# A change to a kernel

A Trainium2 kernel in Tile for eight cores. Each change is traced through the code before it is run; then its result is given, and at the end why.

## The inputs

From the reference program:

~~~python
kernel_name = 'mk_adj_resnorm_d4_adj_r2_f84c0d'
~~~

The reference program's inputs, by name, type and shape, before any split over the cores:

~~~text
x: bfloat16 [4096, 128]
adj: bfloat16 [4096, 4096]
L0_gnn_w_global: bfloat16 [1]
L0_gnn_w_local: bfloat16 [4096]
L0_gnn_W_agg: bfloat16 [128, 128]
L1_gnn_H_v: bfloat16 [128, 1]
L2_gnn_W1: bfloat16 [128, 16]
L2_gnn_W2: bfloat16 [16, 128, 128]
L2_gnn_b: bfloat16 [16, 128]
L3_gnn_W: bfloat16 [128, 128]
L3_gnn_b: bfloat16 [128]
~~~

## The kernel

This version passes the check below.

~~~python
import concourse.bass as bass
from concourse import mybir
from concourse.masks import make_identity
AF = mybir.ActivationFunctionType
OP = mybir.AluOpType
AX = mybir.AxisListType
ET = mybir.EngineType
BF = mybir.dt.bfloat16
F32 = mybir.dt.float32
I32 = mybir.dt.int32
EPS = 1e-5
RING = ("core_a", "core_b", "hbm")
SUM_LO, SUM_HI = 0.007, 8000.0
POOL_MUL = ((0, 2, 4), (5, 6, 7))
SPLIT_Z = (0, 1, 2, 3, 4)
GATHER = "R p q f -> S p R q f"
def input_shard_spec():
    return {"adj": (RING, None), "L0_gnn_w_local": (RING,)}
def kernel(tc, ins, outs):
    nc = tc.nc
    pid = nc.sync.partition_id()
    with tc.sbuf_pool(name="const", bufs=1) as cp, tc.sbuf_pool(name="work", bufs=1) as wk, \
            tc.psum_pool(name="psum", bufs=1) as pp:
        with tc.manual_schedule():
            body(tc, nc, pid, ins, outs, cp, wk, pp)
def body(tc, nc, pid, ins, outs, cp, wk, pp):
    x, adj, out = ins["x"], ins["adj"], outs[0]
    act, dve, pool, pe, sp = nc.scalar, nc.vector, nc.gpsimd, nc.tensor, nc.sync
    A = cp.tile([128, 8, 4, 512], BF, name="A")
    AT = cp.tile([128, 32, 512], BF, name="AT")
    MK = cp.tile([128, 2, 32, 256], BF, name="MK")
    ZE = cp.tile([128, 2, 32, 256], BF, name="ZE")
    xs = cp.tile([128, 16, 2, 128], BF, name="xs")
    xo = cp.tile([128, 4, 128], BF, name="xo")
    sc_all = cp.tile([128, 2, 8, 2], F32, name="sc_all")
    x1_all = cp.tile([128, 2, 8, 2, 129], BF, name="x1_all")
    z_all = cp.tile([128, 2, 8, 2, 129], BF, name="z_all")
    def as_rows(t):
        return t[:].rearrange("p h r q f -> p (h r q f)")[:, 0:4096].rearrange(
            "p (h r q f) -> p h r q f", h=2, r=8, q=2)
    x3_all, o_all = as_rows(x1_all), as_rows(z_all)
    scf32 = ZE[:, 1].rearrange("p t i -> p (t i)").bitcast(F32)
    base = scf32[:, 2048:2560].rearrange("p (b f) -> p b f", b=4)
    sB = scf32[:, 2560:3072]
    wagg = cp.tile([128, 128], BF, name="wagg")
    w1 = cp.tile([128, 16], BF, name="w1")
    w2 = cp.tile([128, 16, 128], BF, name="w2")
    b2 = cp.tile([16, 128], BF, name="b2")
    w3 = cp.tile([128, 128], BF, name="w3")
    hb = cp.tile([128, 128], BF, name="hb")
    b3 = cp.tile([128, 128], BF, name="b3")
    wl = cp.tile([128, 4], BF, name="wl")
    wg = cp.tile([128, 1], BF, name="wg")
    def bank(i, shape, dt, name):
        return pp.tile(shape, dt, name=name, tag=f"b{i}")
    def blocks(h):
        return (2 * h, 2 * h + 1)
    def cols(h):
        return slice(256 * h, 256 * h + 256)
    xr = x.rearrange("(u p q) f -> p u q f", u=16, q=2)
    ar = adj.rearrange("(h p q) j -> p h q j", h=2, q=2)
    def load_a(r, c0=0, c1=512):
        for h in range(2):
            eng = act if h and r == 0 else sp
            eng.dma_start(out=A[:, r, 2 * h:2 * h + 2, c0:c1], in_=ar[:, h, :, 512 * r + c0:512 * r + c1])
    def load_x(u0, u1):
        sp.dma_start(out=xs[:, u0:u1], in_=xr[:, u0:u1])
    load_a(0, 0, 256)
    load_a(0, 256, 512)
    act.preload_act_table_set("natural_log_exp_and_others")
    load_a(1)
    load_x(0, 4)
    sp.dma_start(out=wl[:].rearrange("p (h q) -> p h q", h=2),
                 in_=ins["L0_gnn_w_local"].rearrange("(h p q) -> p h q", h=2, q=2))
    sp.dma_start(out=wg[:], in_=ins["L0_gnn_w_global"][:].partition_broadcast(128))
    load_a(2)
    load_x(4, 8)
    load_a(3)
    load_x(8, 12)
    load_a(4)
    load_x(12, 16)
    load_a(5)
    load_a(6)
    load_a(7)
    sp.dma_start(out=xo[:].rearrange("p (h q) f -> p h q f", h=2),
                 in_=x[bass.ds(pid * 512, 512), :].rearrange("(h p q) f -> p h q f", h=2, q=2))
    sp.dma_start(out=wagg[:], in_=ins["L0_gnn_W_agg"][:, :])
    sp.dma_start(out=hb[:], in_=ins["L1_gnn_H_v"][:, :].rearrange("f o -> (o f)").partition_broadcast(128))
    sp.dma_start(out=w3[:], in_=ins["L3_gnn_W"][:, :])
    sp.dma_start(out=w1[:], in_=ins["L2_gnn_W1"][:, :])
    sp.dma_start(out=b2[:], in_=ins["L2_gnn_b"][:, :])
    sp.dma_start(out=b3[:], in_=ins["L3_gnn_b"][:].partition_broadcast(128))
    sp.dma_start(out=w2[:], in_=ins["L2_gnn_W2"].rearrange("k c f -> c k f"))
    idb = cp.tile([128, 128], BF, name="idb")
    idf = cp.tile([128, 128], F32, name="idf")
    ones = cp.tile([128, 128], F32, name="ones")
    ones_b = cp.tile([128, 1], BF, name="ones_b")
    epst = cp.tile([128, 1], F32, name="epst")
    x1b = wk.tile([128, 4, 129], BF, name="x1b")
    zb = wk.tile([128, 4, 129], BF, name="zb")
    dve.memset(ZE[:, 0, 0:2], 0.0)
    dve.memset(ones[:], 1.0)
    dve.memset(epst[:], EPS)
    make_identity(nc, idb[:])
    make_identity(nc, idf[:])
    pool.memset(ones_b[:], 1.0)
    pool.memset(x1b[:, :, 128:129], 1.0)
    pool.memset(zb[:, :, 128:129], 1.0)
    def keep_clock(n, i, src):
        warm = bank(i, [128, 512], F32, "warm")
        for _ in range(n):
            pe.matmul(warm[:], lhsT=src[:, 0:128], rhs=src, start=True, stop=True)
    keep_clock(5, 1, ZE[:, 0, 0:2, :].rearrange("p t i -> p (t i)"))
    with tc.collective(replica_groups=[list(range(8))], sems=10,
                       shared_outs=[sc_all[:], x1_all[:], z_all[:]]) as cc:
        sems = iter(cc.sems)
        def send(dst, src, pat=GATHER):
            sem = next(sems)
            inc = cc.remote_dma_broadcast_einops(dst, src, remote_sem=sem, repeat=pat)
            return lambda: cc.wait_inc(sem, inc, acquire=[dst])
        def ln_stats(y, bs, name):
            n = len(bs)
            st = wk.tile([128, n, 6], F32, name=name + "st")
            mv = wk.tile([128, n, 2], F32, name=name + "mv")
            rs = wk.tile([128, n], F32, name=name + "rs")
            nm = wk.tile([128, n], F32, name=name + "nm")
            for i, b in enumerate(bs):
                dve.bn_stats(st[:, i], y[:, b])
            for i in range(n):
                dve.bn_aggr(mv[:, i], st[:, i])
            return mv, rs, nm
        def ln_rstd(mv, rs):
            act.activation(rs[:], mv[:, :, 1], AF.Ln, bias=epst[:, 0:1])
            act.activation(rs[:], rs[:], AF.Exp, scale=-0.5)
        def ln_shift(mv, rs, nm):
            dve.scalar_tensor_tensor(nm[:], mv[:, :, 0], -1.0, rs[:], OP.mult, OP.mult)
        def ln_apply(dst, y, bs, rs, nm, engines):
            for i, b in enumerate(bs):
                e = engines[i]
                if e == "a":
                    act.activation(dst(b), y[:, b], AF.Identity, scale=rs[:, i:i + 1], bias=nm[:, i:i + 1])
                else:
                    eng = dve if e == "v" else pool
                    eng.tensor_scalar(dst(b), y[:, b], rs[:, i:i + 1], nm[:, i:i + 1], OP.mult, OP.add)
        sg = wk.tile([128, 5], F32, name="sg")
        s = wk.tile([128, 4], F32, name="s")
        s2 = wk.tile([128, 4], F32, name="s2")
        hc = wk.tile([128, 128], F32, name="hc")
        hm = wk.tile([128, 1], F32, name="hm")
        gb = wk.tile([128, 512], BF, name="gb")
        w3T = wk.tile([128, 128], BF, name="w3T")
        y = wk.tile([128, 4, 128], F32, name="y")
        g_ps = bank(0, [128, 512], F32, "g_ps")
        def slots(u):
            t = 16 * (u % 2) + 2 * (u // 2)
            return slice(t, t + 2)
        def transposes(u):
            p = bank(4 + u % 4, [128, 2, 4, 128], BF, "tp")
            p = [p, bank(2, [128, 2, 4, 128], BF, "tp")] if u == 15 else [p, p]
            for q in range(2):
                for b in range(4):
                    pe.transpose(p[q][:, q, b, :], A[:, u // 2, b, 256 * (u % 2) + q:256 * (u % 2) + 256:2], idb[:])
            dst = AT[:, slots(u)].rearrange("p k (b i) -> p k b i", b=4)
            if u < 15:
                act.copy(dst, p[0][:])
            else:
                act.copy(dst[:, 0], p[0][:, 0])
                dve.tensor_copy(dst[:, 1], p[1][:, 1])
        def layer0(u):
            for q in range(2):
                pe.matmul(g_ps[:], lhsT=xs[:, u, q, :], rhs=AT[:, slots(u)][:, q, :],
                          start=(u == 0 and q == 0), stop=(u == 15 and q == 1))
        def mask(u, eng=dve):
            grp = slots(u).start // 4
            for h in range(2):
                mk, at = MK[:, h, slots(u)], AT[:, slots(u), cols(h)]
                if grp in POOL_MUL[h]:
                    eng.tensor_scalar(mk, at, 0.0, None, OP.not_equal)
                else:
                    eng.tensor_scalar(mk, at, 0.0, -1.0, OP.is_equal, OP.mult)
        for u in range(16):
            if u == 15:
                mask(13)
            transposes(u)
            if u >= 2:
                layer0(u - 2)
            if 2 <= u <= 14:
                mask(u - 2)
            if u == 5:
                dve.tensor_scalar(sg[:, 0:4], wl[:], -1.0, 87.0, OP.mult, OP.min)
                dve.tensor_scalar(sg[:, 4:5], wg[:], -1.0, 87.0, OP.mult, OP.min)
            if u == 7:
                act.activation(sg[:], sg[:], AF.Exp)
            if u == 8:
                dve.tensor_scalar(sg[:], sg[:], 1.0, None, OP.add)
                dve.reciprocal(sg[:], sg[:])
                dve.tensor_scalar(s[:], sg[:, 0:4], sg[:, 4:5], None, OP.mult)
                dve.tensor_scalar(s2[:], s[:], -1.0, 2.0, OP.mult, OP.add)
            if u == 10:
                ps = bank(1, [128, 512], F32, "ps")
                for b in range(4):
                    pe.transpose(ps[:, 128 * b:128 * b + 128], s[:, b:b + 1].to_broadcast([128, 128]), idf[:])
            if u == 11:
                act.copy(sB, ps[:])
        for b in range(4):
            pool.tensor_scalar(base[:, b], xo[:, b], s2[:, b:b + 1], 0.0, OP.mult, OP.add)
        layer0(14)
        layer0(15)
        mask(14, pool)
        x1f = wk.tile([128, 4, 128], F32, name="x1f")
        sco = wk.tile([128, 4], F32, name="sco")
        junk = wk.tile([128, 4, 128], BF, name="junk")
        sraw = wk.tile([128, 4], F32, name="sraw")
        pa = [bank(1 + h, [128, 2, 128], F32, f"pa{h}") for h in range(2)]
        scf = sc_all[:].rearrange("p h r q -> p (h r q)")
        def gate(h):
            dve.tensor_tensor(gb[:, cols(h)], g_ps[:, cols(h)], sB[:, cols(h)], OP.mult)
            for q in range(2):
                b = 2 * h + q
                pe.matmul(pa[h][:, q], lhsT=gb[:, b * 128:(b + 1) * 128], rhs=wagg[:],
                          start=(q == 0), stop=True, skip_group_check=True)
        def stats0(h):
            dve.scalar_tensor_tensor(y[:, 2 * h:2 * h + 2], pa[h][:], 0.0, base[:, 2 * h:2 * h + 2], OP.max, OP.add)
            return ln_stats(y, blocks(h), f"l0{h}")
        def scores(h, mv, rs):
            ln_rstd(mv, rs)
            for b in blocks(h):
                dve.tensor_tensor_reduce(junk[:, b], y[:, b], hc[:], 1.0, 0.0, OP.mult, OP.add, sraw[:, b:b + 1])
            dve.tensor_tensor(sco[:, 2 * h:2 * h + 2], sraw[:, 2 * h:2 * h + 2], rs[:], OP.mult)
            return send(sc_all[:, h], sco[:, 2 * h:2 * h + 2], "R p q -> S p R q")
        def rows1(h, mv, rs, nm, engines):
            ln_shift(mv, rs, nm)
            ln_apply(lambda b: x1b[:, b, 0:128], y, blocks(h), rs, nm, engines)
            return send(x1_all[:, h], x1b[:, 2 * h:2 * h + 2])
        def logits(h, g):
            for t in range(4 * g, 4 * g + 4):
                at = AT[:, t].rearrange("p (h i) -> p h i", h=2)
                if g in SPLIT_Z:
                    dve.tensor_scalar(ZE[:, h, t], at[:, h], scf[:, t:t + 1], 60.0, OP.mult, OP.min)
                elif h == 0:
                    dve.tensor_scalar(ZE[:, :, t], at, scf[:, t:t + 1], 60.0, OP.mult, OP.min)
        def exps(h, g):
            ze = ZE[:, h, 4 * g:4 * g + 4]
            act.activation(ze, ze, AF.Exp)
        def mul_mask(h, g):
            ze = ZE[:, h, 4 * g:4 * g + 4]
            pool.tensor_tensor(ze, ze, MK[:, h, 4 * g:4 * g + 4], OP.mult)
        gate(0)
        gate(1)
        dve.tensor_reduce(hm[:], hb[:], AX.X, OP.add)
        dve.tensor_scalar(hm[:], hm[:], 1.0 / 128, None, OP.mult)
        dve.tensor_scalar(hc[:], hb[:], hm[:, 0:1], None, OP.subtract)
        tw = bank(3, [128, 128], BF, "tw")
        pe.transpose(tw[:], w3[:], idb[:])
        act.copy(w3T[:], tw[:])
        keep_clock(21, 4, AT[:, 0, :])
        l0 = ln0 = stats0(0)
        w_sc = [scores(0, *ln0[:2])]
        w_x1 = [rows1(0, *ln0, "va")]
        w_sc[0]()
        l1 = ln1 = stats0(1)
        logits(0, 0)
        exps(0, 0)
        logits(0, 1)
        w_sc.append(scores(1, *ln1[:2]))
        exps(0, 1)
        w_x1.append(rows1(1, *ln1, "vp"))
        w_x1[0]()
        w_sc[1]()
        w_x1[1]()
        x2b = wk.tile([128, 4, 128], BF, name="x2b")
        x2f = wk.tile([128, 4, 128], F32, name="x2f")
        x3b = wk.tile([128, 4, 128], BF, name="x3b")
        x3f = x1f
        ob = wk.tile([128, 4, 128], BF, name="ob")
        y2 = wk.tile([128, 4, 128], F32, name="y2")
        y3 = y4 = y2
        rec = wk.tile([128, 4], F32, name="rec")
        nT = wk.tile([16, 512], BF, name="nT")
        x2T = wk.tile([128, 512], BF, name="x2T")
        yb = wk.tile([128, 512], BF, name="yb")
        base3 = wk.tile([128, 4, 128], F32, name="base3")
        rsum = wk.tile([128, 4], F32, name="rsum")
        okq = wk.tile([128, 2, 2], BF, name="okq")
        oki = wk.tile([1, 1], I32, name="oki")
        u_sb = wk.tile([128, 4, 4, 256], BF, name="u_sb")
        node = wk.tile([128, 2, 16], BF, name="node")
        x1v = x1_all[:].rearrange("p h r q f -> p (h r q) f")
        zv = z_all[:].rearrange("p h r q f -> p (h r q) f")
        x3v = x3_all.rearrange("p h r q f -> p (h r q) f")
        num = [bank(h, [128, 2, 256], F32, f"num{h}") for h in range(2)]
        started = set()
        def attend(src, h, gs, stop=False):
            for g in gs:
                for t in range(4 * g, 4 * g + 4):
                    for q in range(2):
                        pe.matmul(num[h][:, q, 0:129], lhsT=src[:, h, t, 128 * q:128 * q + 128], rhs=x1v[:, t, :],
                                  start=(h not in started), stop=(stop and g == gs[-1] and t % 4 == 3), skip_group_check=True)
                        started.add(h)
        def row_sums(h):
            rc, sm = rec[:, 2 * h:2 * h + 2], num[h][:, :, 128]
            dve.tensor_scalar(rc, sm, 1e-30, None, OP.max)
            dve.tensor_scalar(okq[:, h], sm, SUM_LO, None, OP.is_ge)
            dve.reciprocal(rc, rc)
            dve.scalar_tensor_tensor(okq[:, h], sm, SUM_HI, okq[:, h], OP.is_le, OP.mult)
        def count_ok(h):
            for q in range(2):
                pe.matmul(ck[:], lhsT=ones_b[:], rhs=okq[:, h, q:q + 1],
                          start=(h == 0 and q == 0), stop=(h == 1 and q == 1), skip_group_check=True)
        def residual1(h):
            for q in range(2):
                b = 2 * h + q
                dve.scalar_tensor_tensor(y2[:, b], num[h][:, q, 0:128], rec[:, b:b + 1], x1f[:, b], OP.mult, OP.add)
        def x2_t(h):
            tp = bank(3, [128, 256], BF, "tp2")
            for q in range(2):
                pe.transpose(tp[:, q * 128:(q + 1) * 128], x2b[:, 2 * h + q], idb[:])
            dve.tensor_copy(x2T[:, cols(h)], tp[:])
        def nodes(h):
            nd = bank(3, [128, 2, 16], F32, "nd")
            for q in range(2):
                c = 256 * h + 128 * q
                pe.matmul(nd[:, q], lhsT=x2T[:, c:c + 128], rhs=w1[:], start=(q == 0), stop=True, skip_group_check=True)
            dve.tensor_copy(node[:], nd[:])
        spreads = {}
        def spread(h, g):
            nb = spreads[h, g] = bank(4 + (g if h else g % 3), [128, 4, 256], BF, "nb")
            for i in range(4):
                for q in range(2):
                    pe.transpose(nb[:, i, q * 128:(q + 1) * 128],
                                 node[:, q, 4 * g + i:4 * g + i + 1].to_broadcast([128, 128]), idb[:])
        def scale_x(h, g):
            dve.tensor_tensor(u_sb[:, g], spreads[h, g][:], x2T[:, cols(h)].unsqueeze(1).to_broadcast([128, 4, 256]), OP.mult)
        def contract(h, g, zp):
            for i in range(4):
                for q in range(2):
                    split = isinstance(zp, list)
                    pe.matmul(zp[q][:] if split else zp[:, q], lhsT=u_sb[:, g, i, q * 128:(q + 1) * 128],
                              rhs=w2[:, 4 * g + i], start=(g == 0 and i == 0 and (split or q == 0)), stop=(g == 3 and i == 3), skip_group_check=True)
        def node_n(h):
            np_ = bank(3, [16, 256], F32, "np")
            pe.matmul(np_[:], lhsT=w1[:], rhs=x2T[:, cols(h)], start=True, stop=True)
            act.copy(nT[:, cols(h)], np_[:])
        for g in range(2, 8):
            logits(0, g)
            exps(0, g)
            if g == 5:
                mask(15)
        for g in POOL_MUL[0]:
            mul_mask(0, g)
        ln_apply(lambda b: x1f[:, b], y, blocks(0), l0[1], l0[2], "pp")
        attend(MK, 0, [1, 3])
        attend(ZE, 0, [1])
        keep_clock(4, 4, AT[:, 0, :])
        attend(MK, 0, [5])
        attend(ZE, 0, [0, 3])
        attend(MK, 0, [6])
        attend(ZE, 0, [2])
        attend(MK, 0, [7])
        attend(ZE, 0, [5, 6, 4, 7], stop=True)
        for g in (5, 6, 7):
            exps(1, g)
        logits(1, 0)
        logits(1, 1)
        ck = bank(2, [1, 1], F32, "ck")
        row_sums(0)
        residual1(0)
        ln0 = ln_stats(y2, blocks(0), "l10")
        attend(MK, 1, [0, 1, 2])
        count_ok(0)
        logits(1, 2)
        ln_rstd(*ln0[:2])
        ln_shift(*ln0)
        ln_apply(lambda b: x2b[:, b], y2, blocks(0), *ln0[1:], "vv")
        exps(1, 0)
        exps(1, 1)
        mul_mask(1, 5)
        mul_mask(1, 6)
        mul_mask(1, 7)
        ln_apply(lambda b: x2f[:, b], y2, blocks(0), *ln0[1:], "pp")
        exps(1, 2)
        logits(1, 3)
        exps(1, 3)
        attend(MK, 1, [3, 4])
        attend(ZE, 1, [5])
        x2_t(0)
        logits(1, 4)
        exps(1, 4)
        attend(ZE, 1, [0])
        nodes(0)
        attend(ZE, 1, [1])
        spread(0, 0)
        ln_apply(lambda b: x1f[:, b], y, blocks(1), l1[1], l1[2], "vv")
        attend(ZE, 1, [6])
        scale_x(0, 0)
        attend(ZE, 1, [2])
        spread(0, 1)
        scale_x(0, 1)
        attend(ZE, 1, [7, 3])
        spread(0, 2)
        scale_x(0, 2)
        attend(ZE, 1, [4], stop=True)
        row_sums(1)
        residual1(1)
        ln1 = ln_stats(y2, blocks(1), "l11")
        spread(0, 3)
        zp0 = bank(7, [128, 2, 128], F32, "zp0")
        contract(0, 0, zp0)
        count_ok(1)
        contract(0, 1, zp0)
        dve.tensor_scalar(oki[:], ck[:], 511.5, None, OP.is_ge)
        contract(0, 2, zp0)
        scale_x(0, 3)
        ln_rstd(*ln1[:2])
        ln_shift(*ln1)
        ln_apply(lambda b: x2b[:, b], y2, blocks(1), *ln1[1:], "vv")
        contract(0, 3, zp0)
        keep_clock(5, 3, AT[:, 0, :])
        act.copy(zb[:, 0:2, 0:128], zp0[:])
        ln_apply(lambda b: x2f[:, b], y2, blocks(1), *ln1[1:], "pp")
        ok = nc.values_load(oki[0:1, 0:1], engines=[ET.PE, ET.Activation, ET.DVE, ET.Pool, ET.SP], min_val=0, max_val=1)
        with tc.If(ok < 1):
            with tc.sbuf_pool(name="fb", bufs=1) as fb:
                mrow = fb.tile([128, 4], F32, name="mrow")
                dgt = fb.tile([128, 128], F32, name="dgt")
                rm = fb.tile([128, 4], F32, name="rm")
                ef = fb.tile([128, 4, 128], BF, name="ef")
                eT = fb.tile([128, 4, 128], BF, name="eT")
                xs32 = xs[:].rearrange("p u q f -> p (u q f)").bitcast(F32)
                acc = xs32[:, 0:516].rearrange("p (b f) -> p b f", b=4)
                zf = xs32[:, 516:1028].rearrange("p (b f) -> p b f", b=4)
                pen = xs32[:, 1028:1540].rearrange("p (b f) -> p b f", b=4)
                sP = bank(4, [128, 128], F32, "sP")
                tP = bank(5, [128, 4, 128], BF, "tP")
                oP = [bank(6 + h, [128, 2, 256], F32, f"oP{h}") for h in range(2)]
                A6 = A[:].rearrange("p r b (h c q) -> p r b h c q", h=2, q=2)
                def true_logits(r, b):
                    dve.tensor_scalar(dgt[:], idf[:], sc_all[:, b // 2, bass.ds(r, 1), b % 2], None, OP.mult)
                    pe.matmul(sP[:], lhsT=ones[:], rhs=dgt[:], start=True, stop=True)
                    a = A6[:, bass.ds(r, 1), :, b // 2, :, b % 2].rearrange("p r b c -> p (r b) c")
                    dve.tensor_scalar(pen, a, 0.0, -3e38, OP.is_equal, OP.mult)
                    for i in range(4):
                        dve.tensor_tensor(zf[:, i], a[:, i], sP[:], OP.mult)
                    dve.tensor_tensor(zf, zf, pen, OP.add)
                dve.memset(mrow[:], -1e38)
                dve.memset(acc, 0.0)
                with tc.For_i(0, 8, 1) as r:
                    for b in range(4):
                        true_logits(r, b)
                        dve.tensor_reduce(rm[:], zf, AX.X, OP.max)
                        dve.tensor_tensor(mrow[:], mrow[:], rm[:], OP.max)
                dve.tensor_scalar(mrow[:], mrow[:], -1.0, None, OP.mult)
                with tc.For_i(0, 8, 1) as r:
                    for b in range(4):
                        true_logits(r, b)
                        for i in range(4):
                            act.activation(ef[:, i], zf[:, i], AF.Exp, bias=mrow[:, i:i + 1])
                            pe.transpose(tP[:, i], ef[:, i], idb[:])
                        dve.tensor_copy(eT[:], tP[:])
                        xv = x1_all[:, b // 2, bass.ds(r, 1), b % 2, :].rearrange("p r f -> p (r f)")
                        for i in range(4):
                            pe.matmul(oP[i // 2][:, i % 2, 0:129], lhsT=eT[:, i], rhs=xv,
                                      start=(i % 2 == 0), stop=True, skip_group_check=True)
                        for h in range(2):
                            dve.tensor_tensor(acc[:, 2 * h:2 * h + 2], acc[:, 2 * h:2 * h + 2], oP[h][:, :, 0:129], OP.add)
                dve.tensor_scalar(mrow[:], acc[:, :, 128], 1e-30, None, OP.max)
                dve.reciprocal(mrow[:], mrow[:])
                for i in range(4):
                    dve.scalar_tensor_tensor(y2[:, i], acc[:, i, 0:128], mrow[:, i:i + 1], x1f[:, i], OP.mult, OP.add)
                lnf = ln_stats(y2, (0, 1, 2, 3), "fb")
                ln_rstd(*lnf[:2])
                ln_shift(*lnf)
                ln_apply(lambda b: x2b[:, b], y2, (0, 1, 2, 3), *lnf[1:], "vvvv")
                ln_apply(lambda b: x2f[:, b], y2, (0, 1, 2, 3), *lnf[1:], "vvvv")
                x2_t(0)
                nodes(0)
                zpf = bank(7, [128, 2, 128], F32, "zpf")
                for g in range(4):
                    spread(0, g)
                    scale_x(0, g)
                    contract(0, g, zpf)
                dve.tensor_copy(zb[:, 0:2, 0:128], zpf[:])
        w_z = [send(z_all[:, 0], zb[:, 0:2])]
        x2_t(1)
        node_n(0)
        nodes(1)
        zp1 = [bank(i, [128, 128], F32, f"zp1{i}") for i in (2, 3)]
        acc2 = [bank(h, [128, 2, 256], F32, f"acc{h}") for h in range(2)]
        def node_bias(h):
            for q in range(2):
                b = 2 * h + q
                pe.matmul(acc2[h][:, q, 0:128], lhsT=nT[:, b * 128:(b + 1) * 128], rhs=b2[:],
                          start=(q == 0), stop=False, skip_group_check=True)
        def spmm2(ih, ts):
            for t in ts:
                for q in range(2):
                    b = 2 * ih + q
                    pe.matmul(acc2[ih][:, q, 0:129], lhsT=AT[:, t, b * 128:(b + 1) * 128], rhs=zv[:, t, :],
                              start=False, stop=(t == 31), skip_group_check=True)
        node_n(1)
        for g in range(4):
            spread(1, g)
            scale_x(1, g)
        node_bias(0)
        node_bias(1)
        w_z[0]()
        contract(1, 0, zp1)
        contract(1, 1, zp1)
        spmm2(0, range(2))
        contract(1, 2, zp1)
        spmm2(0, range(2, 4))
        contract(1, 3, zp1)
        act.copy(zb[:, 2, 0:128], zp1[0][:])
        dve.tensor_copy(zb[:, 3, 0:128], zp1[1][:])
        w_z.append(send(z_all[:, 1], zb[:, 2:4]))
        w_z[1]()
        spmm2(0, range(4, 16))
        spmm2(1, range(16))
        spmm2(0, range(16, 32))
        spmm2(1, range(16, 32))
        keep_clock(9, 2, AT[:, 0, :])
        w_x3 = []
        for h in range(2):
            dve.scalar_tensor_tensor(y3[:, 2 * h:2 * h + 2], acc2[h][:, :, 0:128], 0.0,
                                     x2f[:, 2 * h:2 * h + 2], OP.max, OP.add)
            ln = ln_stats(y3, blocks(h), f"l2{h}")
            ln_rstd(*ln[:2])
            ln_shift(*ln)
            ln_apply(lambda b: x3b[:, b], y3, blocks(h), *ln[1:], "va")
            w_x3.append(send(x3_all[:, h], x3b[:, 2 * h:2 * h + 2]))
            act.copy(rsum[:, 2 * h:2 * h + 2], acc2[h][:, :, 128])
            ln_apply(lambda b: x3f[:, b], y3, blocks(h), *ln[1:], "pp")
        for w in w_x3:
            w()
        for b in range(4):
            dve.scalar_tensor_tensor(base3[:, b], b3[:], rsum[:, b:b + 1], x3f[:, b], OP.mult, OP.add)
        g3 = [bank(4 + h, [128, 256], F32, f"g3{h}") for h in range(2)]
        def spmm3(ih, ts):
            for t in ts:
                pe.matmul(g3[ih][:], lhsT=x3v[:, t, :], rhs=AT[:, t, cols(ih)], start=(t == 0), stop=(t == 31))
        outr = out.rearrange("(r h p q) f -> h p r q f", r=8, h=2, q=2)
        w_o, p4s = [], {}
        def to_sbuf(h):
            c = 256 * h
            act.copy(yb[:, c:c + 128], g3[h][:, 0:128])
            dve.tensor_copy(yb[:, c + 128:c + 256], g3[h][:, 128:256])
        def times_w(h):
            p4 = p4s[h] = bank(6 + h, [128, 2, 128], F32, f"p4{h}")
            for q in range(2):
                b = 2 * h + q
                pe.matmul(p4[:, q], lhsT=yb[:, b * 128:(b + 1) * 128], rhs=w3T[:],
                          start=(q == 0), stop=True, skip_group_check=True)
        def last(h):
            dve.tensor_tensor(y4[:, 2 * h:2 * h + 2], p4s[h][:], base3[:, 2 * h:2 * h + 2], OP.add)
            ln = ln_stats(y4, blocks(h), f"l3{h}")
            ln_rstd(*ln[:2])
            ln_shift(*ln)
            ln_apply(lambda b: ob[:, b], y4, blocks(h), *ln[1:], "va")
            w_o.append(send(o_all[:, h], ob[:, 2 * h:2 * h + 2]))
        spmm3(0, range(16))
        spmm3(1, range(4))
        spmm3(0, range(16, 32))
        to_sbuf(0)
        spmm3(1, range(4, 9))
        times_w(0)
        spmm3(1, range(9, 32))
        last(0)
        to_sbuf(1)
        times_w(1)
        last(1)
        for h in range(2):
            w_o[h]()
            sp.dma_start(out=outr[h], in_=o_all[:, h])
~~~

## The check

Each version is built for the chip and then run in the instruction-level simulator with its race detector on. The run must end, and the outputs must be finite and agree with the reference within bounds. A version can fail by a data race, a semaphore race, a deadlock, NaN or inf, wrong values, a read of memory that it has not written, or a refusal by the build. The simulator fills memory that was never written with NaN and refuses most reads of bytes that still belong to an earlier tile. Tile gives a tile its slot at its first write; tiles of one tag take their slots in the order in which the code first writes them, while other ready work may be reordered; a deadlock over slots is found when the kernel is built.

## Change 1, to the kernel above

~~~diff
--- before.py
+++ after.py
@@ -12,6 +12,7 @@
 RING = ("core_a", "core_b", "hbm")
 SUM_LO, SUM_HI = 0.007, 8000.0
 POOL_MUL = ((0, 2, 4), (5, 6, 7))
+DVE_MUL = ((), (3, 4))
 SPLIT_Z = (0, 1, 2, 3, 4)
 GATHER = "R p q f -> S p R q f"
 def input_shard_spec():
@@ -170,11 +171,11 @@
             for q in range(2):
                 pe.matmul(g_ps[:], lhsT=xs[:, u, q, :], rhs=AT[:, slots(u)][:, q, :],
                           start=(u == 0 and q == 0), stop=(u == 15 and q == 1))
-        def mask(u, eng=dve):
+        def mask(u, eng=dve, halves=(0, 1)):
             grp = slots(u).start // 4
-            for h in range(2):
+            for h in halves:
                 mk, at = MK[:, h, slots(u)], AT[:, slots(u), cols(h)]
-                if grp in POOL_MUL[h]:
+                if grp in POOL_MUL[h] + DVE_MUL[h]:
                     eng.tensor_scalar(mk, at, 0.0, None, OP.not_equal)
                 else:
                     eng.tensor_scalar(mk, at, 0.0, -1.0, OP.is_equal, OP.mult)
@@ -206,7 +207,7 @@
             pool.tensor_scalar(base[:, b], xo[:, b], s2[:, b:b + 1], 0.0, OP.mult, OP.add)
         layer0(14)
         layer0(15)
-        mask(14, pool)
+        mask(14, pool, (0,))
         x1f = wk.tile([128, 4, 128], F32, name="x1f")
         sco = wk.tile([128, 4], F32, name="sco")
         junk = wk.tile([128, 4, 128], BF, name="junk")
@@ -242,9 +243,9 @@
         def exps(h, g):
             ze = ZE[:, h, 4 * g:4 * g + 4]
             act.activation(ze, ze, AF.Exp)
-        def mul_mask(h, g):
+        def mul_mask(h, g, eng=pool):
             ze = ZE[:, h, 4 * g:4 * g + 4]
-            pool.tensor_tensor(ze, ze, MK[:, h, 4 * g:4 * g + 4], OP.mult)
+            eng.tensor_tensor(ze, ze, MK[:, h, 4 * g:4 * g + 4], OP.mult)
         gate(0)
         gate(1)
         dve.tensor_reduce(hm[:], hb[:], AX.X, OP.add)
@@ -338,7 +339,7 @@
                     pe.matmul(zp[q][:] if split else zp[:, q], lhsT=u_sb[:, g, i, q * 128:(q + 1) * 128],
                               rhs=w2[:, 4 * g + i], start=(g == 0 and i == 0 and (split or q == 0)), stop=(g == 3 and i == 3), skip_group_check=True)
         def node_n(h):
-            np_ = bank(3, [16, 256], F32, "np")
+            np_ = bank(h, [16, 256], F32, "np")
             pe.matmul(np_[:], lhsT=w1[:], rhs=x2T[:, cols(h)], start=True, stop=True)
             act.copy(nT[:, cols(h)], np_[:])
         for g in range(2, 8):
@@ -346,6 +347,8 @@
             exps(0, g)
             if g == 5:
                 mask(15)
+            if g == 7:
+                mask(14, dve, (1,))
         for g in POOL_MUL[0]:
             mul_mask(0, g)
         ln_apply(lambda b: x1f[:, b], y, blocks(0), l0[1], l0[2], "pp")
@@ -381,42 +384,40 @@
         exps(1, 2)
         logits(1, 3)
         exps(1, 3)
-        attend(MK, 1, [3, 4])
         attend(ZE, 1, [5])
         x2_t(0)
         logits(1, 4)
         exps(1, 4)
         attend(ZE, 1, [0])
         nodes(0)
-        attend(ZE, 1, [1])
+        attend(ZE, 1, [6, 1])
         spread(0, 0)
         ln_apply(lambda b: x1f[:, b], y, blocks(1), l1[1], l1[2], "vv")
-        attend(ZE, 1, [6])
         scale_x(0, 0)
+        mul_mask(1, 3, dve)
         attend(ZE, 1, [2])
         spread(0, 1)
         scale_x(0, 1)
         attend(ZE, 1, [7, 3])
+        mul_mask(1, 4, dve)
         spread(0, 2)
         scale_x(0, 2)
         attend(ZE, 1, [4], stop=True)
+        spread(0, 3)
         row_sums(1)
         residual1(1)
         ln1 = ln_stats(y2, blocks(1), "l11")
-        spread(0, 3)
         zp0 = bank(7, [128, 2, 128], F32, "zp0")
         contract(0, 0, zp0)
         count_ok(1)
+        dve.tensor_scalar(oki[:], ck[:], 511.5, None, OP.is_ge)
+        scale_x(0, 3)
         contract(0, 1, zp0)
-        dve.tensor_scalar(oki[:], ck[:], 511.5, None, OP.is_ge)
         contract(0, 2, zp0)
-        scale_x(0, 3)
         ln_rstd(*ln1[:2])
         ln_shift(*ln1)
-        ln_apply(lambda b: x2b[:, b], y2, blocks(1), *ln1[1:], "vv")
+        ln_apply(lambda b: x2b[:, b], y2, blocks(1), *ln1[1:], "va")
         contract(0, 3, zp0)
-        keep_clock(5, 3, AT[:, 0, :])
-        act.copy(zb[:, 0:2, 0:128], zp0[:])
         ln_apply(lambda b: x2f[:, b], y2, blocks(1), *ln1[1:], "pp")
         ok = nc.values_load(oki[0:1, 0:1], engines=[ET.PE, ET.Activation, ET.DVE, ET.Pool, ET.SP], min_val=0, max_val=1)
         with tc.If(ok < 1):
@@ -432,7 +433,7 @@
                 pen = xs32[:, 1028:1540].rearrange("p (b f) -> p b f", b=4)
                 sP = bank(4, [128, 128], F32, "sP")
                 tP = bank(5, [128, 4, 128], BF, "tP")
-                oP = [bank(6 + h, [128, 2, 256], F32, f"oP{h}") for h in range(2)]
+                oP = [bank(h, [128, 2, 256], F32, f"oP{h}") for h in range(2)]
                 A6 = A[:].rearrange("p r b (h c q) -> p r b h c q", h=2, q=2)
                 def true_logits(r, b):
                     dve.tensor_scalar(dgt[:], idf[:], sc_all[:, b // 2, bass.ds(r, 1), b % 2], None, OP.mult)
@@ -474,16 +475,17 @@
                 ln_apply(lambda b: x2f[:, b], y2, (0, 1, 2, 3), *lnf[1:], "vvvv")
                 x2_t(0)
                 nodes(0)
-                zpf = bank(7, [128, 2, 128], F32, "zpf")
                 for g in range(4):
                     spread(0, g)
                     scale_x(0, g)
-                    contract(0, g, zpf)
-                dve.tensor_copy(zb[:, 0:2, 0:128], zpf[:])
+                    contract(0, g, zp0)
+        keep_clock(1, 2, AT[:, 0, :])
+        x2_t(1)
+        act.copy(zb[:, 0:2, 0:128], zp0[:])
         w_z = [send(z_all[:, 0], zb[:, 0:2])]
-        x2_t(1)
-        node_n(0)
+        keep_clock(1, 2, AT[:, 0, :])
         nodes(1)
+        keep_clock(1, 2, AT[:, 0, :])
         zp1 = [bank(i, [128, 128], F32, f"zp1{i}") for i in (2, 3)]
         acc2 = [bank(h, [128, 2, 256], F32, f"acc{h}") for h in range(2)]
         def node_bias(h):
@@ -497,24 +499,21 @@
                     b = 2 * ih + q
                     pe.matmul(acc2[ih][:, q, 0:129], lhsT=AT[:, t, b * 128:(b + 1) * 128], rhs=zv[:, t, :],
                               start=False, stop=(t == 31), skip_group_check=True)
-        node_n(1)
         for g in range(4):
             spread(1, g)
             scale_x(1, g)
-        node_bias(0)
-        node_bias(1)
-        w_z[0]()
-        contract(1, 0, zp1)
-        contract(1, 1, zp1)
-        spmm2(0, range(2))
-        contract(1, 2, zp1)
-        spmm2(0, range(2, 4))
-        contract(1, 3, zp1)
+        for g in range(4):
+            contract(1, g, zp1)
+        node_n(0)
+        node_n(1)
         act.copy(zb[:, 2, 0:128], zp1[0][:])
         dve.tensor_copy(zb[:, 3, 0:128], zp1[1][:])
         w_z.append(send(z_all[:, 1], zb[:, 2:4]))
+        w_z[0]()
         w_z[1]()
-        spmm2(0, range(4, 16))
+        node_bias(0)
+        spmm2(0, range(16))
+        node_bias(1)
         spmm2(1, range(16))
         spmm2(0, range(16, 32))
         spmm2(1, range(16, 32))
~~~

### Trace

1. Hunks in order.
 - `DVE_MUL = ((), (3, 4))` is a new constant.
 - `mask` gains `halves` and uses `POOL_MUL[h] + DVE_MUL[h]` (MK contents).
 - The pool call becomes `mask(14, pool, (0,))`.
 - `mul_mask` gains `eng`.
 - `node_n` moves from bank 3 to bank h.
 - The layer 1 loop adds `mask(14, dve, (1,))` at g == 7.
 - The attention section drops `attend(MK, 1, [3, 4])`, moves ZE group 6, adds two DVE multiplies, moves `spread(0, 3)`, `oki` and `scale_x(0, 3)`, splits x2b over DVE and ACT, and drops a `keep_clock` and the zb copy.
 - In the fallback, `oP` moves from banks 6, 7 to 0, 1, and `zpf` is replaced by `zp0`.
 - After the If: one-shot `keep_clock` calls on bank 2, `x2_t(1)`, then the zb copy.
 - The layer 2 section puts all `contract(1, g)` first, then `node_n`, the second send, both waits, the biases and the sums.

2. Does each half 1 group get exactly one form of masking? A non-edge has logit 0 and exp 1, so either MK holds -1 there and is added through `attend(MK, ...)`, or MK holds 0/1 and multiplies ZE. For h=1 the added groups are [0, 1, 2]; the multiplied ones are 5, 6, 7 on GpSimd and 3, 4 on VectorE. `mask` takes `not_equal` for exactly 3, 4, 5, 6, 7 of h=1. The eight groups are covered once. For h=0 `DVE_MUL[0]` is empty, leaving MK [1, 3, 5, 6, 7] and products 0, 2, 4.

3. Who writes MK[:, 1] for groups 3 and 4? `slots(u)` starts at 16*(u%2) + 2*(u//2). u=12 gives 12, u=14 gives 14: group 3 is slots 12 to 15. u=1 gives 16, u=3 gives 18: group 4. `mask(12)`, `mask(1)` and `mask(3)` write both halves in the first loop. u=14 is split: h=0 on GpSimd, h=1 on VectorE after `exps(0, 7)`. The first reader of MK[:, 1, 14:16] is `mul_mask(1, 3, dve)`, far later. Half 0's reader `attend(MK, 0, [1, 3])` still follows the GpSimd write. Every byte has a writer.

4. Is ZE multiplied between its exp and its matmul? `exps(1, 3)` and `exps(1, 4)` are traced ahead of both multiplies. `mul_mask(1, 3, dve)` precedes `attend(ZE, 1, [7, 3])`; `mul_mask(1, 4, dve)` precedes `attend(ZE, 1, [4], stop=True)`. Group 6's multiply on GpSimd is also ahead of `attend(ZE, 1, [6, 1])`. The ZE list is 5, 0, 6, 1, 2, 7, 3, 4, each once, with stop on the last. The start flag belongs to `attend(MK, 1, [0, 1, 2])`, so nothing later clears the bank. Operands are bf16 SBUF tensors from partition 0, legal for a VectorE `tensor_tensor`.

5. ZE[:, 1] also carries `base` and `sB`. `base` is f32 2048:2560, thus bf16 4096:5120, slots 16 to 19, group 4. `logits(1, 4)` overwrites it after `stats0(1)` has read it, and the new multiply comes after that. No live value is lost.

6. Does the moved check make a cycle? PE order: attend group 4, `spread(0, 3)`, `contract(0, 0)`, `count_ok(1)`, contracts 1, 2, 3. VectorE order: `scale_x(0, 2)`, `row_sums(1)`, `residual1(1)`, statistics, `oki`, `scale_x(0, 3)`, then the norm. `oki` needs `count_ok(1)`, which needs `row_sums(1)` and `contract(0, 0)`; the latter needs `scale_x(0, 0)`, already passed. `contract(0, 3)` needs `scale_x(0, 3)`, which needs only `spread(0, 3)` and its VectorE predecessors. `spread(0, 3)` takes bank 4 after `scale_x(0, 0)` read the earlier tile. There is no loop.

7. The x2b rows for block 3 now come from ScalarE with `AF.Identity`, scale and bias per partition, SBUF to SBUF. The Trainium skill (ScalarE: Activation LUTs) says cheap functions such as identity are filler in every table set, so Ln/Exp work is undisturbed. Its first reader, `x2_t(1)`, is traced later and Tile orders it.

8. Fallback banks. `oP` is first written in banks 0, 1; the preceding tiles there are `num[0]` and `num[1]`, last read by `residual1(0)` and `residual1(1)`, both before the If. `sP` takes bank 4 after `scale_x(0, 3)`; `tP` takes bank 5 after `scale_x(0, 1)`. `zp0` in bank 7 now lives through the If: does another b7 tile get written meanwhile? `spread(0, g)` uses 4 + g%3, so 4, 5, 6, 4. None touches 7.

9. Is `zp0` right on both paths? Without the branch it holds the four contracts. With it, `contract(0, 0, zp0)` issues g=0, i=0, q=0 with start=True. The Trainium skill (PSUM) says first_mm clears the bits of the whole 2 KiB bank in the quadrants written, so q=1 overwrites on its first matmul and the sums restart. `act.copy(zb[:, 0:2, 0:128], zp0[:])` after the If reads the applicable result. The ones column was set at the start, and the send follows the copy.

10. After the If: bank 2 had `ck`, last read by `oki`; the `warm` tiles follow, then `zp1[0]` at `contract(1, 0)`. Bank 3 goes `tp2`, `nd`, `zp1[1]`, with `nd` read into `node` before. `spread(1, 3)` takes bank 7 after the zb copy, which is traced earlier. No tile is reused after its successor's first write.

11. `acc2` is created before the `np` tiles in tags b0, b1. Could that reverse their slots and lock? The slot comes at first write: `node_n(0)` and `node_n(1)` write first, ScalarE empties each into nT, then `node_bias(h)` writes `acc2[h]`. A [16, 256] F32 output is 1 KiB per partition, inside a bank.

12. Accumulation in `acc2`: `node_bias(0)` starts the bank, then `spmm2(0, range(16))`; `node_bias(1)` starts bank 1 before `spmm2(1, range(16))`. Column 128 is not in the bias, but its bit was cleared, so its first write overwrites. Slots 0 to 15 and 16 to 31 run once per half.

13. Could the later `w_z[0]` hang or race across cores? Sends remain in the order z0, z1, and each takes the next of ten semaphores; the total is still ten. Both sends precede both waits, so no core withholds data from a peer. Both waits precede the first read of zv. A peer's x3 overwrites x1_all only after receiving this core's second z, whose contract depends on finished attention; fallback reads of x1_all lie earlier still. The o writes into z_all depend on x3 from all cores, sent after `spmm2`.

14. Forecast: no fault was found. The riskiest new access is `zp0` held across the If and read afterwards; it is closed by `spread` using only banks 4 to 6 there and by the start flag in `contract(0, 0, zp0)`. The remaining doubt is Tile's handling of that tile around the branch. A pass is expected.

Verdict before the run: it passes the check (chance of passing: 85 in 100).

### Result

The version passed the check.

## Why change 1 passed

A near version deadlocked:

~~~text
concourse.bass_interp.DeadlockException: Deadlock detected!
Tile oP1_971 (needed by I-1027, BassTileLoopBlock from kernel.py::454) is waiting for a slot of tag 'b7' of pool 'psum' (bufs=1); all of that tag's slots are held by zp0_901.
If the tiles on a line above must be live at the same time, raise bufs= for their tag or give some of them another tag.
Core 0, ins I-1131, InstTensorScalarPtr from kernel.py::467 deadlocked waiting for instruction I-1070, InstActivation from kernel.py::458 to complete in instruction I-1131
Core 0, ins I-1131, InstTensorScalarPtr from kernel.py::467 deadlocked waiting for instruction I-1122, InstActivation from kernel.py::458 to complete in instruction I-1131
[cut]
~~~

From that version to this one:

~~~diff
--- before.py
+++ after.py
@@ -434,5 +434,5 @@
                 sP = bank(4, [128, 128], F32, "sP")
                 tP = bank(5, [128, 4, 128], BF, "tP")
-                oP = [bank(6 + h, [128, 2, 256], F32, f"oP{h}") for h in range(2)]
+                oP = [bank(h, [128, 2, 256], F32, f"oP{h}") for h in range(2)]
                 A6 = A[:].rearrange("p r b (h c q) -> p r b h c q", h=2, q=2)
                 def true_logits(r, b):
~~~

The place that could most easily break is `zp0`, a tile of tag `b7` in a pool with `bufs=1`. Four contracts write it before the If, and its last reader, `act.copy(zb[:, 0:2, 0:128], zp0[:])`, now stands after the If. The tile therefore holds the only `b7` slot through the whole branch, and nothing inside may need a new tile of that tag.

The near version kept `bank(6 + h, ...)` for `oP`, so `oP1` asked for `b7` inside the branch. Its message says so: `oP1_971` "is waiting for a slot of tag 'b7'", "all of that tag's slots are held by zp0_901". The release needs a read that follows the branch, and the branch waits for the release. The InstTensorScalarPtr lines in the message are likely consequences.

This version writes `bank(h, ...)`. Tags `b0` and `b1` were last held by `num[0]` and `num[1]`, whose last readers, `residual1(0)` and `residual1(1)`, stand before the If. Dropping `zpf` removes the other `b7` request in the branch.

In the starting kernel the copy stood before the If, so `zp0` was released and `6 + h` was safe. The rule comes from the message and the code. Such a deadlock yields no program, so nothing reaches a chip.

The trace in hindsight. The forecast was right. Step 8 decided it: it placed `oP` in banks 0 and 1 after the last reads of `num`, saw that `zp0` "now lives through the If", and asked whether another `b7` tile is written meanwhile. Step 14 credits `spread` and the start flag; the line the near run singles out is `oP` at `bank(h, ...)`, which step 8 checked without saying that bank 7 would deadlock. The pass settles the build-time part of step 14's doubt about the tile around the branch. Whether the fallback arm computes right values is not shown by the printed result: which arm ran is not stated. No step rested on left-out lines.

To carry over. When a change moves a tile's last read past an If, list every tile first written inside the branch under the same single-slot tag, including those in loops; drop each, raise `bufs=` for the tag, or give it another tag, such as one whose last reader stands before the branch.
